# A change to a kernel

A Trainium2 kernel in Tile. Each change is traced through the code before it is run; then its result is given, and at the end why.

## The inputs

From the reference program:

~~~python
kernel_name = 'mk_conv_attn_hybrid_d4_conv_nhwc128_9c205d'
~~~

The reference program's inputs, by name, type and shape:

~~~text
x: float32 [8, 56, 56, 128]
L0_conv_w_in: float32 [128, 128]
L0_conv_b_in: float32 [128]
L0_conv_dw_w: float32 [128, 1, 3, 3]
L0_conv_dw_b: float32 [128]
L0_conv_bn_g: float32 [128]
L0_conv_bn_b: float32 [128]
L0_conv_bn_m: float32 [128]
L0_conv_bn_v: float32 [128]
L0_conv_w_off: float32 [128, 72]
L0_conv_b_off: float32 [72]
L0_conv_w_msk: float32 [128, 36]
L0_conv_b_msk: float32 [36]
L0_conv_w_out: float32 [128, 128]
L0_conv_b_out: float32 [128]
L0_conv_ln1_g: float32 [128]
L0_conv_ln1_b: float32 [128]
L0_conv_w_fc1: float32 [128, 512]
L0_conv_b_fc1: float32 [512]
L0_conv_w_fc2: float32 [512, 128]
L0_conv_b_fc2: float32 [128]
L0_conv_ln2_g: float32 [128]
L0_conv_ln2_b: float32 [128]
L0_conv_gamma1: float32 [128]
L0_conv_gamma2: float32 [128]
L2_attn_W_k: float32 [128, 128]
L2_attn_W_q: float32 [128, 128]
L2_attn_W_v: float32 [128, 128]
L2_attn_W_o: float32 [128, 128]
L2_ffn_gate_w: float32 [64, 128]
L2_ffn_gate_b: float32 [64]
L2_ffn_weight1: float32 [64, 129, 512]
L2_ffn_weight2: float32 [64, 513, 128]
L3_attn_w_in: float32 [384, 128]
L3_attn_w_out: float32 [128, 128]
L3_attn_b_out: float32 [128]
L3_attn_ln_w: float32 [128]
L3_ffn_gate_w: float32 [64, 128]
L3_ffn_gate_b: float32 [64]
L3_ffn_weight1: float32 [64, 129, 512]
L3_ffn_weight2: float32 [64, 513, 128]
~~~

## The kernel

This version passes the check below. Parts that the changes do not touch are left out, as marked.

~~~python
from contextlib import ExitStack
import concourse.bass as bass
import concourse.tile as tile
from concourse import mybir
from concourse._compat import with_exitstack
from concourse.masks import make_identity
F32 = mybir.dt.float32
I32 = mybir.dt.int32
AF = mybir.ActivationFunctionType
ALU = mybir.AluOpType
AX = mybir.AxisListType
PSUM = bass.MemoryType.PSUM
DRAM = bass.MemoryType.DRAM
NB, IH, IW, C = 8, 56, 56, 128
S = IH * IW
T = 112
NT = S // T
GT = 4
NG = NT // GT
QC = GT * T
# ... lines 21 to 36 left out
E, HID, EG = 64, 512, 4
# ... lines 38 to 40 left out
TG, NTT = 4, NB * S // 128
QB, NJ = 512, S // 512
REST = S - NJ * QB
# ... lines 44 to 92 left out
def transpose_group(nc, k, ps, tag, dst, src, copy):
    p = ps.tile([128, GT, T], F32, tag=tag, name="p_tr")
    for i in range(GT):
        nc.tensor.transpose(p[:, i, :], src[:, i, :], k.ident[:T, :T])
    copy(dst, p.rearrange("p a b -> p (a b)"))
def conv_layer(tc, k, x, w, z):
    nc = tc.nc
    n_batch = x.shape[0]
    with ExitStack() as ctx:
        cp = ctx.enter_context(tc.tile_pool(name="l0c", bufs=1))
        dp = ctx.enter_context(tc.tile_pool(name="l0d", bufs=1, space=DRAM))
# ... lines 104 to 115 left out
        q.w1 = cp.tile([C, R4], F32, name="w1")
        nc.sync.dma_start(q.w1, w["w_fc1"])
        q.w2 = cp.tile([C, 4, C], F32, name="w2")
        nc.sync.dma_start(q.w2, w["w_fc2"].rearrange("(f p) c -> p f c", p=128))
        q.b1 = col(nc, cp, w["b_fc1"], "b1")
        q.b_out = col(nc, cp, w["b_out"], "b_out")
        q.b2 = col(nc, cp, w["b_fc2"], "b2")
# ... lines 123 to 133 left out
        with ExitStack() as pre:
            ip = pre.enter_context(tc.tile_pool(name="l0i", bufs=1))
# ... lines 136 to 175 left out
            hp = pre.enter_context(tc.tile_pool(name="l0h", bufs=2))
# ... lines 177 to 345 left out
def sample_near(tc, k, q, n_batch):
    nc = tc.nc
    with ExitStack() as ctx:
        bp = ctx.enter_context(tc.tile_pool(name="snb", bufs=1))
        op = ctx.enter_context(tc.tile_pool(name="sno", bufs=1))
        xp = ctx.enter_context(tc.tile_pool(name="snx", bufs=3))
        hp = ctx.enter_context(tc.tile_pool(name="snh", bufs=1))
        rp = ctx.enter_context(tc.tile_pool(name="snr", bufs=2))
        wp = ctx.enter_context(tc.tile_pool(name="snw", bufs=2))
        ps = ctx.enter_context(tc.tile_pool(name="sns", bufs=4, space=PSUM))
        pst = ctx.enter_context(tc.tile_pool(name="snt", bufs=2, space=PSUM))
        psp = ctx.enter_context(tc.tile_pool(name="snp", bufs=2, space=PSUM))
        WS = KP * GRP + SW * GRP - (PX - 1) * GRP
# ... lines 359 to 365 left out
        def weights(n):
            nc.gpsimd.memset(windows[:, :, :, : 5 * GRP], 0.0)
            for r0 in range(0, PH, 2):
# ... lines 369 to 392 left out
                for p in range(NP):
                    i, j = p // 3, p % 3
                    pr = rp.tile([T, 2 * PX, 3, 3 * GRP], F32, name="pr")[:, : n_r * PX]
# ... lines 396 to 405 left out
        def turn(t):
            first = t * WS - (t // PX * SW + t % PX) * GRP
# ... lines 408 to 411 left out
            copy = nc.vector.tensor_copy if t % 3 == 2 else nc.scalar.copy
# ... lines 413 to 438 left out
        def finish(n, r, xt, zt):
            p = ps.tile([C, QC], F32, tag="m", name="p_y")
            nc.tensor.matmul(
                p,
                q.w_out,
                smp[:, r * GT : (r + 1) * GT].rearrange("p t a -> p (t a)"),
                start=True,
                stop=True,
            )
            yT = wp.tile([C, QC], F32, name="yT")
            nc.scalar.activation(yT, p, AF.Identity, bias=q.b_out)
            yield from mlp(tc, k, q, wp, ps, n, r, yT, xt, zt)
# ... lines 451 to 454 left out
        drain([weights(0)])
# ... lines 456 to 529 left out
    nc.scalar.activation(mT, p, AF.Identity, bias=q.b2)
# ... lines 531 to 538 left out
def sample_any(tc, k, q, x, n):
    nc = tc.nc
    with ExitStack() as ctx:
        bp = ctx.enter_context(tc.tile_pool(name="sab", bufs=1))
        wp = ctx.enter_context(tc.tile_pool(name="saw", bufs=1))
        ps = ctx.enter_context(tc.tile_pool(name="sap", bufs=6, space=PSUM))
        idx = bp.tile([T, NT, GP], I32, name="idx")
        wt = bp.tile([T, NT, GP, 4], F32, name="wt4")
        with tc.tile_pool(name="sac", bufs=1) as tp:
            corner_table(tc, k, q, x, n, tp, ps)
        with tc.tile_pool(name="saa", bufs=1) as tp:
# ... lines 550 to 590 left out
def corner_table(tc, k, q, x, n, bp, ps):
# ... lines 592 to 596 left out
    xp = bp.tile([C, XPAD], F32, name="xp")
# ... lines 598 to 616 left out
    for i in range(PT):
# ... lines 618 to 631 left out
        src = p.rearrange("p c (g d) -> p g c d", g=GRP)
# ... lines 633 to 653 left out
    py = bp.tile([T, 1], F32, name="py")
# ... lines 655 to 683 left out
    at = bp.tile([T, 2, NT, GP], F32, name="at")
# ... lines 685 to 724 left out
def whiten_layer(tc, k, z, y):
    nc = tc.nc
    n_half = -(-WCOLS // WSTEP) // 2
    first = (0, -WHALF % WSTEP)
# ... lines 729 to 731 left out
    with ExitStack() as ctx:
        bp = ctx.enter_context(tc.tile_pool(name="l1b", bufs=1))
        wp = ctx.enter_context(tc.tile_pool(name="l1w", bufs=3))
        sp = ctx.enter_context(tc.tile_pool(name="l1s", bufs=2))
        ps = ctx.enter_context(tc.tile_pool(name="l1p", bufs=3, space=PSUM))
# ... lines 737 to 749 left out
        for h in range(2):
            rows = slice(h * WB, (h + 1) * WB)
# ... lines 752 to 813 left out
        for _ in range(WITER):
# ... lines 815 to 834 left out
        for c in range(0, WHALF, WC):
# ... lines 836 to 848 left out
            for h in range(2):
                k_, off = divmod(h * WHALF + c, IW * C)
# ... lines 851 to 857 left out
def load_tokens(nc, dst, src):
    nc.sync.dma_start(dst, src.rearrange("(t p) c -> p t c", p=T))
# ... lines 860 to 875 left out
def attention_keys(tc, k, w, yv, kT_out, va_out, low, bias, small, sels):
    nc = tc.nc
    n_b = yv.shape[0]
    with ExitStack() as ctx:
        cp = ctx.enter_context(tc.tile_pool(name="akc", bufs=1))
        zero = cp.tile([128, S], F32, name="zero")
        nc.gpsimd.memset(zero, 0.0)
        for sel in sels:
            rows = sel.rearrange("(r s) o -> r (s o)", s=S)
            for a in range(0, n_b * E, 128):
                nc.scalar.dma_start(rows[a : a + 128], zero)
        bp = ctx.enter_context(tc.tile_pool(name="akb", bufs=2))
        ps = ctx.enter_context(tc.tile_pool(name="akp", bufs=6, space=PSUM))
        vas = []
        for i in range(2):
            va = cp.tile([128, 2, KT, 4, 32], F32, name=f"va{i}")
# ... lines 892 to 897 left out
        for n in range(n_b):
# ... lines 899 to 914 left out
            kT = bp.tile([128, 2, S], F32, name="kT", bufs=1)
# ... lines 916 to 931 left out
            va = vas[n % 2]
# ... lines 933 to 963 left out
        nc.vector.tensor_scalar(bias, low, 1.0, None, ALU.subtract)
# ... lines 965 to 969 left out
def first_rows(nc, pool):
    first = pool.tile([128, 2], F32, name="first")
    nc.gpsimd.memset(first[:E, :1], 0.0)
    nc.gpsimd.memset(first[E:, :1], float(S))
    nc.gpsimd.iota(
        first[:, 1:],
        pattern=[[0, 1]],
        base=0,
        channel_multiplier=S,
# ... lines 979 to 993 stand in the diff
    yield "any"
    idx = wp.tile([128, 8], mybir.dt.uint32, name="idx")
    nc.vector.max_index(idx, best, pr)
    ntop = wp.tile([128, 1], F32, name="ntop")
    nc.vector.tensor_scalar(ntop, best[:, :1], -1.0, None, ALU.mult)
    for _ in range(pause):
        yield "any"
    tots = wp.tile([128, parts], F32, name="tots")
    for i in range(parts):
        some = pr[:, i * n : (i + 1) * n]
        nc.scalar.activation(
            some, some, AF.Exp, bias=ntop, accum_out=tots[:, i : i + 1]
        )
        if pause:
            yield "any"
    vals = wp.tile([128, 8], F32, name="vals")
    nc.scalar.activation(vals, best, AF.Exp, bias=ntop)
    at = wp.tile([128, 2, 8], F32, name="at")
# ... lines 1012 to 1036 left out
        for _ in range(min(pause, 2)):
# ... lines 1038 to 1056 left out
    for _ in range(1 + pause):
# ... lines 1058 to 1060 left out
    for j in range(8):
# ... lines 1062 to 1069 left out
        if pause and j % 2:
            yield "any"
    nc.vector.tensor_reduce(pool, got.rearrange("p j c -> p c j"), AX.X, ALU.add)
    if pause:
        yield "any"
# ... lines 1075 to 1077 left out
    nc.vector.tensor_copy(x_out, p)
    if not pause:
        yield from spread_values()
# ... lines 1081 to 1098 stand in the diff
        psa = ctx.enter_context(tc.tile_pool(name="ata", bufs=1, space=PSUM))
# ... lines 1100 to 1105 stand in the diff
        for g in range(2):
            for j in range(4):
                a = 64 * g + DK * j
                nc.sync.dma_start(wo[32 * j : 32 * j + DK, g], w.wo[a : a + DK])
# ... lines 1110 to 1136 stand in the diff
                va.rearrange("p t j d -> p (t j d)"),
                va_in[n, g, :, c * QB : c * QB + tiles * 128],
            )
            keys[n, g, c] = kT, va
        def key_tile(n, g, t, j):
            kT = keys[n, g, t // 4][0]
            m = min(128, S - 128 * t)
            a = t % 4 * 128
            return kT[32 * j : 32 * j + 32, a : a + m]
# ... lines 1146 to 1148 left out
        def scores(b, i):
            kind, ts = b.steps[i]
            q = keys[b.n, b.g, b.j][0]
            width = q.shape[1]
            m = min(128, S - 128 * ts[0])
            ss = [pss.tile([128, 2, QB], F32, tag="s", name="p_s") for _ in range(2)]
            for u, t in enumerate(ts):
                for j in range(4):
# ... lines 1157 to 1159 left out
                        q[32 * j : 32 * j + 32],
                        start=True,
                        stop=True,
# ... lines 1163 to 1174 stand in the diff
                return
# ... lines 1176 to 1182 stand in the diff
                nc.vector.transpose(
                    x[:, :, a, 2 * h : 2 * h + 2].rearrange("p q h b f -> p (h b) q f"),
                    e.rearrange("p h (b q f) -> p (h b) q f", b=4, q=4),
# ... lines 1186 to 1192 stand in the diff
                if {u, v} == {2, 3}:
                    nc.gpsimd.tensor_copy(dst, src)
                else:
                    nc.sync.dma_start(dst, src)
            for u in range(4):
                r = slice(32 * u, 32 * u + 32)
                nc.gpsimd.tensor_copy(into[r, u], x[r, u])
        def weighted(b, i, av):
            kind, ts = b.steps[i]
            es = exps.pop((b, i))
            width = keys[b.n, b.g, b.j][0].shape[1]
            m = min(128, S - 128 * ts[0])
            for u, t in enumerate(ts):
                for j in range(4):
                    nc.tensor.matmul(
# ... lines 1208 to 1211 left out
                        stop=(i == len(b.steps) - 1 and u == len(ts) - 1),
                    )
        def transposed_sums(b, i):
            yt = turned.pop((b, i))
            p = psm.tile([128, QB], F32, tag="a", name="p_t")
            for c in range(4):
                if c == 2:
                    yield
                for j in range(4):
                    nc.tensor.matmul(
                        p[32 * j : 32 * j + 32, : QB // 2],
                        value_tile(b.n, b.g, 4 * b.j + c, j),
                        yt[:, :, :, j, c].rearrange("p q a f -> p a q f"),
                        start=(c == 0),
                        stop=(c == 3),
                    )
            add(b, i // 2, p[:, : QB // 2], [i % 2])
        def add(b, c, p, halves):
            if (b.n, b.g, c) not in accs:
                accs[b.n, b.g, c] = ap.tile([128, QB], F32, name="acc"), set()
            acc, begun = accs[b.n, b.g, c]
            some = begun & set(halves)
            assert some in (set(), set(halves))
            to = acc[:, halves[0] * (QB // 2) : (halves[-1] + 1) * (QB // 2)]
            if some:
                nc.vector.tensor_tensor(to, to, p, ALU.add)
            else:
                nc.vector.tensor_copy(to, p)
# ... lines 1240 to 1248 stand in the diff
                rows = slice(c * QB, c * QB + width)
# ... lines 1250 to 1256 stand in the diff
                nc.vector.transpose(x.rearrange("p b d -> p (b d)"), acc)
                r = wp.tile([128, QB // 32], F32, name="r")[:, : width // 32]
                nc.vector.reciprocal(r, x[:, :, DK])
# ... lines 1260 to 1266 left out
                yield "any"
                yield "any"
                yield "pe"
                p = psm.tile([128, 4, C], F32, tag="a", name="p_o")[:m, :nt]
                for i in range(nt):
                    nc.tensor.matmul(
                        p[:, i], acc[:, i * m : (i + 1) * m], wo[:, g], start=True, stop=True
                    )
                nc.vector.tensor_tensor(tg, tg, p, ALU.add)
# ... lines 1276 to 1282 stand in the diff
                st = wp.tile([128, 4, 6], F32, name="st")
                mv = wp.tile([128, 4, 2], F32, name="mv")
                for i in range(nt):
                    nc.vector.bn_stats(st[:m, i], tg[:, i])
# ... lines 1287 to 1291 left out
                yield "any"
                yield "any"
                yield "any"
# ... lines 1295 to 1297 left out
                yield "any"
                xn = wp.tile([128, 4, C], F32, tag="xn", name="xn")[:m, :nt]
                for i in range(nt):
                    nc.scalar.activation(
                        xn[:, i],
                        tg[:, i],
                        AF.Identity,
                        bias=ms[:, i : i + 1],
                        scale=rs[:, i : i + 1],
                    )
                yield "any"
                yield "pe"
                p = psm.tile([128, QB], F32, tag="a", name="p_xt")[:, :width]
# ... lines 1311 to 1314 left out
                xT = wp.tile([C, QB], F32, name="xT")[:, :width]
                nc.scalar.copy(xT, p)
                yield "any"
                yield "pe"
                e = slice(E * h, E * h + E)
# ... lines 1320 to 1333 stand in the diff
                return False
            used = wants[0] == "pe"
            try:
                wants[0] = next(later[0])
            except StopIteration:
                later.pop(0)
                wants[0] = "any"
            return used
        def ready(at):
            return pend and at - pend[0][0] >= LAG
        line = [(b, i) for b in steps for i in range(len(b.steps))]
        for c in (0, NJ, 1, 2):
            load(0, 0, c)
# ... lines 1347 to 1352 stand in the diff
            if in_part in (4, 8, 12):
                load(b.n, b.g, 3 + in_part // 4 - 1)
            if in_part in (64, 70, 76, 82) and (b.n, b.g) != parts[-1]:
                nxt = parts[parts.index((b.n, b.g)) + 1]
                load(*nxt, (0, NJ, 1, 2)[(in_part - 64) // 6])
# ... lines 1358 to 1360 left out
            want = later and wants[0] == "pe"
            if half:
                next(half.pop(), None)
                turn_taken = True
                go_on(False)
            elif ready(at) and not (turn_taken and want):
                half.append(transposed_sums(*pend.pop(0)[1]))
                next(half[0])
                go_on(False)
            else:
                turn_taken = False
                go_on(True)
            if i == 0:
                av = psa.tile([128, QB], F32, tag="av", name="av")
            weighted(b, i, av)
# ... lines 1376 to 1389 stand in the diff
            if ends and ends[0][0] <= at and not any(
# ... lines 1391 to 1431 stand in the diff
        nc.tensor.transpose(
            p[:, i].rearrange("p j d -> p (j d)"),
            av_sb[:, i * T : (i + 1) * T],
# ... lines 1435 to 1438 left out
    nc.vector.tensor_tensor(
        att[:, c * GT : (c + 1) * GT, 64 * g : 64 * g + 64].rearrange(
            "p i (j d) -> p i j d", j=4
        ),
        p[:, :, :, :DK],
# ... lines 1444 to 1450 stand in the diff
        wp = ctx.enter_context(tc.tile_pool(name="anw", bufs=3))
        pss = ctx.enter_context(tc.tile_pool(name="ans", bufs=2, space=PSUM))
        psa = ctx.enter_context(tc.tile_pool(name="ana", bufs=2, space=PSUM))
        psm = ctx.enter_context(tc.tile_pool(name="anm", bufs=2, space=PSUM))
        kT = bp.tile([128, S], F32, name="kT")
# ... lines 1456 to 1462 stand in the diff
        nc.gpsimd.memset(top, 0.0)
        n = S // 8
        for t in range(NT):
            for j in range(4):
                rows = slice(32 * j, 32 * j + DK)
                for c in range(4):
                    p = pss.tile([T, 2, 512], F32, tag="s", name="p_max")
                    for u in range(2):
                        a = (2 * c + u) * n
                        nc.tensor.matmul(
                            p[:, u, :n],
                            qT[rows, t * T : (t + 1) * T],
                            kT[rows, a : a + n],
# ... lines 1476 to 1498 left out
        for c in range(NG):
            av = psa.tile([128, QC], F32, tag="av", name="av")
            for t, m in key_tiles():
                for jj in range(2):
                    s = pss.tile([128, 2, 512], F32, tag="s", name="p_s")
                    for u in range(2):
                        rows = slice(32 * (2 * jj + u), 32 * (2 * jj + u) + 32)
# ... lines 1506 to 1528 left out
    nc.vector.tensor_reduce(top, pr, AX.X, ALU.max, negate=True)
    tot = wp.tile([E, 1], F32, name="tot")
    nc.scalar.activation(pr, pr, AF.Exp, bias=top, accum_out=tot)
# ... lines 1532 to 1537 left out
def route(tc, k, t_sb, gate_w, gate_b, pool_out, sel_out):
    nc = tc.nc
    with ExitStack() as ctx:
        bp = ctx.enter_context(tc.tile_pool(name="rtb", bufs=1))
        wp = ctx.enter_context(tc.tile_pool(name="rtw", bufs=2))
        ps = ctx.enter_context(tc.tile_pool(name="rtp", bufs=4, space=PSUM))
        ps1 = ctx.enter_context(tc.tile_pool(name="rtp1", bufs=1, space=PSUM))
        xn = bp.tile([T, NT, C], F32, name="xn")
        xT = bp.tile([C, S], F32, name="xT")
        norm_and_transpose(nc, k, wp, ps, "m", t_sb, xn, xT)
        pr = bp.tile([E, S], F32, name="pr")
        for c in range(NG):
            cols = slice(c * QC, (c + 1) * QC)
            p = ps.tile([E, QC], F32, tag="m", name="p_g")
            nc.tensor.matmul(p, gate_w, xT[:, cols], start=True, stop=True)
            nc.vector.tensor_scalar(pr[:, cols], p, gate_b, None, ALU.add)
        sel = bp.tile([E, S], F32, name="sel")
        select_tokens(nc, wp, pr, sel)
        nc.sync.dma_start(sel_out, sel)
        acc = ps1.tile([C, E], F32, name="acc")
        for g in range(NG):
            p = ps.tile([T, GT, E], F32, tag="m", name="p_sel")
            for i in range(GT):
                t = g * GT + i
                nc.tensor.transpose(
                    p[:, i], sel[:, t * T : (t + 1) * T], k.ident[:E, :E]
                )
            sT = wp.tile([T, GT, E], F32, name="sT")
            nc.scalar.copy(sT, p)
            for i in range(GT):
                t = g * GT + i
                nc.tensor.matmul(
                    acc, xn[:, t], sT[:, i], start=(t == 0), stop=(t == NT - 1)
                )
        out = wp.tile([C, E], F32, name="pooled")
        nc.vector.tensor_copy(out, acc)
        nc.sync.dma_start(pool_out, out)
def spread(tc, t_sb, sel_in, out_in):
    nc = tc.nc
    with ExitStack() as ctx:
        bp = ctx.enter_context(tc.tile_pool(name="spb", bufs=1))
        ps = ctx.enter_context(tc.tile_pool(name="spp", bufs=3, space=PSUM))
# ... lines 1580 to 1583 left out
        for g in range(NG):
# ... lines 1585 to 1590 left out
            tiles = slice(g * GT, (g + 1) * GT)
# ... lines 1592 to 1595 left out
        bp = ctx.enter_context(tc.tile_pool(name="lcb", bufs=1))
        wp = ctx.enter_context(tc.tile_pool(name="lcw", bufs=3))
        ps = ctx.enter_context(tc.tile_pool(name="lcp", bufs=4, space=PSUM))
# ... lines 1599 to 1633 left out
def context_weights(tc, k, w, pool, ctx_in, max_in):
    nc = tc.nc
    n_b = ctx_in.shape[0]
    cw = pool.tile([C, C], F32, name="cw")
    with ExitStack() as ctx:
        bp = ctx.enter_context(tc.tile_pool(name="cwb", bufs=1))
        ps = ctx.enter_context(tc.tile_pool(name="cwp", bufs=1, space=PSUM))
        parts = bp.tile([C, n_b, C + 1], F32, name="parts")
# ... lines 1642 to 1647 left out
        nc.scalar.activation(tops, tops, AF.Exp, bias=top)
# ... lines 1649 to 1671 left out
def linear_attention(tc, k, w, cw, t_sb, xT_in):
    nc = tc.nc
    G = GT * H3
    with ExitStack() as ctx:
        bp = ctx.enter_context(tc.tile_pool(name="lab", bufs=1))
        wp = ctx.enter_context(tc.tile_pool(name="law", bufs=3))
        ps = ctx.enter_context(tc.tile_pool(name="lap", bufs=6, space=PSUM))
# ... lines 1679 to 1681 left out
        for g in range(NG):
# ... lines 1683 to 1700 left out
            qT = wp.tile([C, QC], F32, name="qT")
# ... lines 1702 to 1720 left out
def pieces(lo, n):
    out = []
    while n:
        b, at = divmod(lo, S)
        m = min(n, S - at)
        out.append((b, at, m))
        lo, n = lo + m, n - m
    return out
def staggered(gens):
    flight = []
    for g in gens:
        flight.append(g)
        advance(flight, len(flight))
    while flight:
        advance(flight, len(flight))
# ... lines 1736 to 1761 stand in the diff
        for g in gs:
            self.fetch1(g)
            self.fetch2(g)
def expert_layer(tc, k, weights, x, out, between=None):
    nc = tc.nc
    n_b = out.shape[0]
    n_g = E // EG
    with ExitStack() as ctx:
        ctx.enter_context(tc.manual_schedule(engines=None))
        cp = ctx.enter_context(tc.tile_pool(name="elc", bufs=1))
        hp = ctx.enter_context(tc.tile_pool(name="elh", bufs=3))
        ps = ctx.enter_context(tc.tile_pool(name="elp", bufs=2, space=PSUM))
        o_all = cp.tile([128, n_g, C], F32, name="o_all")
        hs, hTs = {}, {}
        b1s, b2s = {}, {}
        def biases(g):
            es = slice(g * EG, g * EG + EG)
            b1s[g] = hp.tile([EG, HID], F32, name="b1")
            nc.scalar.dma_start(b1s[g], weights.weight1[es, C, :])
# ... lines 1781 to 1787 stand in the diff
                nc.tensor.matmul(p[r], x[:, g * EG + i], w1[:, i], start=True, stop=False)
            nc.tensor.matmul(p, k.rows4, b1, start=False, stop=True)
            hs[g] = hp.tile([128, HID], F32, name="h")
            nc.scalar.activation(hs[g], p, AF.Gelu)
        def turned(g):
            h = hs.pop(g)
            p = ps.tile([128, 4, 128], F32, tag="t", name="p_ht")
            for f in range(4):
                nc.tensor.transpose(p[:, f], h[:, f * 128 : (f + 1) * 128], k.ident)
# ... lines 1797 to 1803 stand in the diff
                for i in range(EG):
                    r = slice(32 * i, 32 * i + 32)
                    nc.tensor.matmul(
                        p[r], hT[:, f, r], w2[:, i, f], start=(f == 0), stop=False
                    )
            nc.tensor.matmul(p, k.rows4, b2, start=False, stop=True)
# ... lines 1810 to 1812 left out
        for i in range(n_g + 2):
            if i < n_g:
                hidden(i)
                if i + 2 < n_g:
                    weights.fetch1(i + 2)
# ... lines 1818 to 1837 left out
def spread_group(nc, pool, p, g, sel_in, oe):
    at = 0
# ... lines 1840 to 1843 left out
    for b, a, m in runs:
        rows = slice(E * (b % 2), E * (b % 2) + E)
# ... lines 1846 to 1848 left out
    for i in range(TG):
        b = (g * TG + i) * 128 // S
        rows = slice(E * (b % 2), E * (b % 2) + E) if len(runs) == 1 else slice(0, 2 * E)
# ... lines 1852 to 1870 left out
def bounded_sums(tc, k, w, t, sel_in, oe_in, qT_out, total):
    nc = tc.nc
    with ExitStack() as ctx:
        bp = ctx.enter_context(tc.tile_pool(name="bsb", bufs=1))
        sp = ctx.enter_context(tc.tile_pool(name="bss", bufs=3))
        wp = ctx.enter_context(tc.tile_pool(name="bsw", bufs=3))
        ps = ctx.enter_context(tc.tile_pool(name="bsp", bufs=3, space=PSUM))
# ... lines 1878 to 1886 left out
        def group(g):
            tg = t[:, g * TG : (g + 1) * TG]
# ... lines 1889 to 1947 left out
            qT = wp.tile([C, TG * 128], F32, name="qT", bufs=2)
# ... lines 1949 to 1955 left out
        bp = ctx.enter_context(tc.tile_pool(name="owb", bufs=1))
        ps = ctx.enter_context(tc.tile_pool(name="owp", bufs=1, space=PSUM))
# ... lines 1958 to 1987 left out
):
    nc = tc.nc
    gate_w, gate_b = gate
    HT = 2 * S // 128
    with ExitStack() as ctx:
        bp = ctx.enter_context(tc.tile_pool(name="orb", bufs=1))
        sp = ctx.enter_context(tc.tile_pool(name="ors", bufs=1))
        pp = ctx.enter_context(tc.tile_pool(name="orr", bufs=2))
        wp = ctx.enter_context(tc.tile_pool(name="orw", bufs=3))
        ps = ctx.enter_context(tc.tile_pool(name="orp", bufs=4, space=PSUM))
        ps2 = ctx.enter_context(tc.tile_pool(name="orq", bufs=2, space=PSUM))
        first = first_rows(nc, bp)
        prs = {}
# ... lines 2001 to 2003 left out
        def group(g):
            cols = slice(g * TG * 128, (g + 1) * TG * 128)
            qT = wp.tile([C, TG, 128], F32, name="qT", bufs=4)
# ... lines 2007 to 2019 left out
            tg = t[:, g * TG : (g + 1) * TG]
# ... lines 2021 to 2053 left out
            for b, a, m in pieces(g * TG * 128, TG * 128):
                if b // 2 not in prs:
                    prs[b // 2] = pp.tile([128, S], F32, name="pr")
# ... lines 2057 to 2060 left out
                nc.scalar.activation(
# ... lines 2062 to 2064 left out
                    bias=gate_b[r],
# ... lines 2066 to 2084 left out
def last_spread(tc, k, t, sel_in, oe_in, out):
    nc = tc.nc
    ov = flat_tiles(out)
    with ExitStack() as ctx:
        sp = ctx.enter_context(tc.tile_pool(name="lss", bufs=3))
        ps = ctx.enter_context(tc.tile_pool(name="lsp", bufs=6, space=PSUM))
        bp = ctx.enter_context(tc.tile_pool(name="lsb", bufs=1))
        oe = load_experts(nc, bp, oe_in)
        def group(g):
            tg = t[:, g * TG : (g + 1) * TG]
# ... lines 2095 to 2101 left out
    with tc.tile_pool(name="kbp", bufs=1, space=PSUM) as ps:
# ... lines 2103 to 2137 left out
def token_layers(tc, k, a, y, out):
    nc = tc.nc
    n_b = out.shape[0]
    with ExitStack() as ctx:
        cp = ctx.enter_context(tc.tile_pool(name="tlc", bufs=1))
        dp = ctx.enter_context(tc.tile_pool(name="tld", bufs=1, space=DRAM))
        t_a = dp.tile([n_b, S, C], F32, name="t_a")
        t_b = dp.tile([n_b, S, C], F32, name="t_b")
        t_c = dp.tile([n_b, S, C], F32, name="t_c")
        kT_d = dp.tile([n_b, 2, 128, S], F32, name="kT_d")
        va_d = dp.tile([n_b, 2, 128, KT * 128], F32, name="va_d")
# ... lines 2149 to 2151 left out
        sel_f = [dp.tile([n_b * E * S, 1], F32, name=f"sel_d{i}") for i in range(2)]
        sel_d = [
            a.rearrange("(n e s) o -> n e (s o)", n=n_b, e=E) for a in sel_f
        ]
        pool_d = [dp.tile([n_b, C, E], F32, name=f"pool_d{i}") for i in range(2)]
        oe_d = [dp.tile([n_b, E, C], F32, name=f"oe_d{i}") for i in range(2)]
        w = Consts()
        with (
            tc.tile_pool(name="tlp", bufs=2, space=PSUM) as ps,
            tc.tile_pool(name="tlr", bufs=1) as rp,
        ):
# ... lines 2163 to 2172 left out
            gates = [
                gate_weights(
                    nc, k, cp, rp, ps, a[f"L{i}_ffn_gate_w"], a[f"L{i}_ffn_gate_b"], f"gate{i}"
# ... lines 2176 to 2183 left out
        with tc.tile_pool(name="tlk", bufs=1) as rp:
# ... lines 2185 to 2187 left out
        yv = y.rearrange("n h w c -> n (h w) c")
        low = cp.tile([128, 1], F32, name="low")
        bias = cp.tile([128, 1], F32, name="bias")
        small = cp.tile([1, 1], I32, name="small")
        attention_keys(tc, k, w, yv, kT_d, va_d, low, bias, small, sel_f)
        qT_d = dp.tile([C, n_b * S], F32, name="qT_d")
# ... lines 2194 to 2229 stand in the diff
                total = up.tile([C, C + 1], F32, name="total")
                bounded_sums(tc, k, w, t, sel_d[0], oe_d[0], qT_d, total)
                cw2 = up.tile([C, 2 * C], F32, name="cw2")
                output_weights(tc, k, w, total, cw2)
                outputs_and_routes(
                    tc, k, w, cw2, gates[1], t, qT_d, t_p, sel_f[1], x, weights
                )
        with both.Else():
            for m in range(n_b // 2):
                nc.sync.dma_start(pairs[m], t_q[m])
            with tc.For_i(0, n_b) as n:
                with tc.tile_pool(name="tok2", bufs=1) as up:
                    tn = up.tile([T, NT, C], F32, name="t")
                    load_tokens(nc, tn, t_a[n])
                    spread(tc, tn, sel_d[0][n], oe_d[0][n])
                    nc.sync.dma_start(t_b[n].rearrange("(t p) c -> p t c", p=T), tn)
                    linear_context(tc, k, w, tn, xT_d[n], ctx_d[n], max_d[n])
            with tc.tile_pool(name="tok5", bufs=1) as up:
                cw = context_weights(tc, k, w, up, ctx_d, max_d)
                with tc.For_i(0, n_b) as n:
# ... lines 2250 to 2253 left out
                    gw, gb = gates[1]
# ... lines 2255 to 2262 left out
def conv_attn_hybrid_kernel(ctx, tc, a, out):
    cp = ctx.enter_context(tc.tile_pool(name="const", bufs=1))
    dp = ctx.enter_context(tc.tile_pool(name="between", bufs=1, space=DRAM))
    n_b = a["x"].shape[0]
# ... lines 2267 to 2287 left out
_OUT = ((NB, IH, IW, C), "float32")
def kernel(**inputs):
# ... lines 2290 to 2300 left out
    shape, dtype = _OUT
# ... lines 2302 to 2308 left out
~~~

## The check

Each version is built for the chip and then run in the instruction-level simulator with its race detector on. The run must end, and the outputs must be finite and agree with the reference within bounds. A version can fail by a data race, a semaphore race, a deadlock, NaN or inf, wrong values, a read of memory that it has not written, or a refusal by the build. The simulator fills memory that was never written with NaN and refuses most reads of bytes that still belong to an earlier tile. Tile gives a tile its slot at its first write; tiles of one tag take their slots in the order in which the code first writes them, while other ready work may be reordered; a deadlock over slots is found when the kernel is built.

## Change 1, to the kernel above

~~~diff
--- before.py
+++ after.py
@@ -979,15 +979,13 @@
         allow_small_or_imprecise_dtypes=True,
     )
     return first
-def choose(nc, k, wp, sp, ps, first, pr, m, rows, sel_out, x_out, pause=0):
+def choose(
+    nc, k, wp, sp, ps, first, pr, m, rows, sel_out, x_out, pause=0, bests=None
+):
     parts = 4 if pause else 1
     n = S // parts
     best = wp.tile([128, 8], F32, name="best")
-    if pause:
-        bests = wp.tile([128, parts, 8], F32, name="bests")
-        for i in range(parts):
-            nc.vector.max(bests[:, i], pr[:, i * n : (i + 1) * n])
-            yield "any"
+    if bests is not None:
         nc.vector.max(best, bests.rearrange("p a b -> p (a b)"))
     else:
         nc.vector.max(best, pr)
@@ -1081,18 +1079,18 @@
 class Block:
     def __init__(self, n, g, j, steps):
         self.n, self.g, self.j, self.steps = n, g, j, steps
-def attend(tc, k, w, bias, y, kT_in, va_in, t_out, gate, pool_out, sel_out):
+def attend(
+    tc, k, w, bias, y, kT_in, va_in, t_out, gate, xr, sel_out, room, room2, first_loads
+):
     nc = tc.nc
     n_b = y.shape[0]
     gate_w, gate_b = gate
     yf = y.rearrange("n h w c -> n (h w) c")
     with ExitStack() as ctx:
         ctx.enter_context(tc.manual_schedule(engines=None))
-        kp = ctx.enter_context(tc.tile_pool(name="atk", bufs=9))
+        kp = ctx.enter_context(tc.tile_pool(name="atk", bufs=2))
         bp = ctx.enter_context(tc.tile_pool(name="atb", bufs=1))
-        ep = ctx.enter_context(tc.tile_pool(name="ate", bufs=6))
-        xp = ctx.enter_context(tc.tile_pool(name="atx", bufs=2))
-        yp = ctx.enter_context(tc.tile_pool(name="aty", bufs=3))
+        vp = ctx.enter_context(tc.tile_pool(name="atv", bufs=1))
         ap = ctx.enter_context(tc.tile_pool(name="atc", bufs=13))
         wp = ctx.enter_context(tc.tile_pool(name="atw", bufs=1))
         pss = ctx.enter_context(tc.tile_pool(name="ats", bufs=3, space=PSUM))
@@ -1100,6 +1098,21 @@
         psm = ctx.enter_context(tc.tile_pool(name="atm", bufs=1, space=PSUM))
         dp = ctx.enter_context(tc.tile_pool(name="atd", bufs=1, space=DRAM))
         half_way = [dp.tile([S, C], F32, name=f"t_h{i}") for i in range(2)]
+        big = room.rearrange("p a b -> p (a b)")
+        def cut(ap, n):
+            return [ap[:, i : i + n] for i in range(0, ap.shape[1], n)]
+        squares = cut(big[:, : 5 * 8 * QB], 8 * QB)
+        kTs = cut(big[:, 5 * 8 * QB :], QB)
+        es_at = cut(room2[:, : 6 * 2 * QB], 2 * QB)
+        vas = cut(room2[:, 6 * 2 * QB :], QB)
+        more = vp.tile([128, (len(kTs) - len(vas)) * QB], F32, name="vas")
+        vas += cut(more, QB)
+        turns = {"x": (squares[:2], []), "y": (squares[2:], [])}
+        turns.update({"e": (es_at, []), "kT": (kTs, []), "va": (vas, [])})
+        def slot(name):
+            all_, used = turns[name]
+            used.append(None)
+            return all_[(len(used) - 1) % len(all_)]
         first = first_rows(nc, bp)
         wo = bp.tile([128, 2, C], F32, name="wo")
         nc.gpsimd.memset(wo, 0.0)
@@ -1110,27 +1123,30 @@
         parts = [(n, g) for n in range(n_b) for g in range(2)]
         steps = []
         for n, g in parts:
+            last = (n, g) == parts[-1]
             for j in range(NJ):
                 own = [("own", [t]) for t in (*range(4 * j, 4 * j + 4), KT - 1)]
                 others = [(j + d) % NJ for d in range(1, 4 if 2 * j < NJ else 3)]
+                if last:
+                    others = range(j + 1, NJ)
                 us = [2 * c + u for c in others for u in range(2)]
                 kinds = []
                 for i, u in enumerate(us):
                     kinds += [("off", [2 * u]), ("off", [2 * u + 1])]
-                    while len(own) * len(us) > 5 * (len(us) - 1 - i):
+                    while len(others) > 1 and len(own) * len(us) > 5 * (len(us) - 1 - i):
                         kinds.append(own.pop(0))
-                steps.append(Block(n, g, j, kinds))
-                if j == 2:
+                steps.append(Block(n, g, j, kinds + own))
+                if j == (0 if last else 2):
                     kinds = [("own", list(range(t, t + 8))) for t in range(0, KT - 1, 8)]
                     steps.append(Block(n, g, NJ, kinds + [("own", [KT - 1])]))
         keys, accs, exps, later, pend = {}, {}, {}, [], []
         def load(n, g, c):
             if c < NJ:
-                kT = kp.tile([128, QB], F32, name="kT")
-                va = kp.tile([128, 4, 4, 32], F32, name="va")
+                kT = slot("kT")
+                va = slot("va").rearrange("p (t j d) -> p t j d", t=4, j=4)
             else:
-                kT = kp.tile([128, REST], F32, name="kTr", bufs=2)
-                va = kp.tile([128, 1, 4, 32], F32, name="var", bufs=2)
+                kT = kp.tile([128, REST], F32, name="kTr")
+                va = kp.tile([128, 1, 4, 32], F32, name="var")
             m, tiles = kT.shape[1], va.shape[1]
             nc.sync.dma_start(kT, kT_in[n, g, :, c * QB : c * QB + m])
             nc.sync.dma_start(
@@ -1163,12 +1179,16 @@
                     )
             es = []
             for s in ss:
-                e = ep.tile([128, 2, QB], F32, name="e")
+                e = slot("e").rearrange("p (h f) -> p h f", h=2)
                 cols = slice(0, len(ts) * width)
                 nc.scalar.activation(e[:m, :, cols], s[:m, :, cols], AF.Exp, bias=bias[:m])
                 es.append(e)
             exps[b, i] = es
         turned = {}
+        def square(name):
+            return slot(name).rearrange(
+                "p (q a h b f) -> p q a h b f", q=4, a=2, h=4, b=4
+            )
         def turn(b, i):
             kind, (t, *_) = b.steps[i]
             if kind != "off":
@@ -1176,7 +1196,7 @@
             es = exps[b, i]
             a = t % 2
             if a == 0:
-                x = xp.tile([128, 4, 2, 4, 4, 32], F32, name="x")
+                x = square("x")
                 turned[b, t // 2] = x
             x = turned[b, t // 2]
             for h, e in enumerate(es):
@@ -1186,7 +1206,7 @@
                 )
             if a == 0:
                 return
-            into = yp.tile([128, 4, 2, 4, 4, 32], F32, name="y")
+            into = square("y")
             turned[b, t // 2] = into
             for u, v in MOVES:
                 dst, src = into[32 * v : 32 * v + 32, u], x[32 * u : 32 * u + 32, v]
@@ -1240,9 +1260,15 @@
             begun |= set(halves)
         def finish(n, g):
             h = n % 2
+            last = (n, g) == parts[-1]
+            queue = nc.scalar if last else nc.sync
             if g and h == 0:
                 prs[n // 2] = bp.tile([128, S], F32, name="pr")
-            for c in range(NJ + 1):
+            if g and h:
+                bests = bp.tile([128, NJ + 1, 8], F32, name="bests")
+            for c in (0, NJ, *range(1, NJ)) if last else range(NJ + 1):
+                while last and not summed(c):
+                    yield "any"
                 width = min(QB, S - c * QB)
                 m = min(128, width)
                 nt = width // m
@@ -1250,7 +1276,7 @@
                 t_sb = wp.tile([128, 4, C], F32, name="t", bufs=2)
                 tg = t_sb[:m, :nt]
                 src = half_way[h][rows] if g else yf[n, rows]
-                nc.sync.dma_start(tg, src.rearrange("(i p) c -> p i c", p=m))
+                queue.dma_start(tg, src.rearrange("(i p) c -> p i c", p=m))
                 acc = accs.pop((n, g, c))[0]
                 x = wp.tile([128, QB // 32, 32], F32, tag="xn", name="turned")
                 x = x[:, : width // 32]
@@ -1276,7 +1302,7 @@
                 yield "any"
                 at = slice(h * S + c * QB, h * S + c * QB + width)
                 dst = t_out[n // 2][at] if g else half_way[h][rows]
-                nc.sync.dma_start(dst.rearrange("(i p) c -> p i c", p=m), tg)
+                queue.dma_start(dst.rearrange("(i p) c -> p i c", p=m), tg)
                 if not g:
                     continue
                 pr = prs[n // 2]
@@ -1320,14 +1346,28 @@
                 p = psm.tile([128, QB], F32, tag="a", name="p_g")[e, :width]
                 nc.tensor.matmul(p, gate_w, xT, start=True, stop=True)
                 nc.vector.tensor_scalar(pr[e, rows], p, gate_b[e], None, ALU.add)
+                if h:
+                    nc.vector.max(bests[:, c], pr[:, rows])
             if g and h:
                 m = n // 2
-                out = wp.tile([C, 2, E], F32, name="pooled")
                 yield from choose(
-                    nc, k, wp, bp, psm, first, prs.pop(m), m, t_out[m], sel_out, out, 4
-                )
-                nc.sync.dma_start(pool_out[2 * m : 2 * m + 2].rearrange("n c e -> c n e"), out)
-        prs, ends = {}, []
+                    nc,
+                    k,
+                    wp,
+                    bp,
+                    psm,
+                    first,
+                    prs.pop(m),
+                    m,
+                    t_out[m],
+                    sel_out,
+                    xr[:, 2 * m : 2 * m + 2],
+                    0 if last else 4,
+                    bests,
+                )
+        prs, ends, ended = {}, [], set()
+        def summed(c):
+            return c in ended and not half and not any(x[1][1] // 2 == c for x in pend)
         wants = ["any"]
         def go_on(pe_free):
             if not later or (wants[0] == "pe" and not pe_free):
@@ -1347,6 +1387,7 @@
         scores(*line[0])
         turn(*line[0])
         av, in_part, turn_taken, half = None, 0, False, []
+        loads = list(first_loads)
         for at, (b, i) in enumerate(line):
             if b.j == 0 and i == 0:
                 in_part = 0
@@ -1376,14 +1417,19 @@
             kind, ts = b.steps[i]
             if kind == "off" and ts[0] % 2:
                 pend.append((at, (b, ts[0] // 2)))
+            last = (b.n, b.g) == parts[-1]
             if i == len(b.steps) - 1:
+                if last:
+                    ended.add(b.j)
                 if b.j < NJ:
                     add(b, b.j, av, [0, 1])
                 else:
                     acc = ap.tile([128, REST], F32, name="acc_r", bufs=3)
                     nc.vector.tensor_copy(acc, av[:, :REST])
                     accs[b.n, b.g, NJ] = acc, None
-                if b.j == NJ - 1:
+                if last and b.j == 0:
+                    later.append(finish(b.n, b.g))
+                if b.j == NJ - 1 and not last:
                     ends.append((at + 4, b.n, b.g))
             if at + 1 < len(line):
                 turn(*line[at + 1])
@@ -1391,41 +1437,46 @@
                 (x[1][0].n, x[1][0].g) == ends[0][1:] for x in pend
             ) and not half:
                 later.append(finish(*ends.pop(0)[1:]))
-        for _, x in pend:
-            half.append(transposed_sums(*x))
-        for x in half:
-            for _ in x:
-                pass
-        for _, n, g in ends:
-            later.append(finish(n, g))
+            if last and b.j in (NJ - 2, NJ - 1):
+                go_on(not half)
+                squared = b.j == NJ - 1 or i > max(
+                    x for x, step in enumerate(b.steps) if step[0] == "off"
+                )
+                if squared and not pend and not half and len(loads) > 2:
+                    loads.pop(0)()
+        assert not pend and not half and not ends
         while later:
             go_on(True)
-def attend_any(tc, k, w, yv, kT_in, va_in, t_out, gate_w, gate_b, pool_out, sel_out):
+            if loads:
+                loads.pop(0)()
+        while loads:
+            loads.pop(0)()
+def attend_any(
+    tc, k, w, yv, kT_in, va_in, t_out, gate_w, gate_b, pool_out, sel_out, room
+):
     nc = tc.nc
     n_b = yv.shape[0]
+    t, att = room[:T, :NT], room[:T, NT : 2 * NT]
+    qT = room.rearrange("p a b -> p (a b)")[:, 2 * NT * C : 2 * NT * C + S]
     with tc.For_i(0, n_b) as n:
-        with tc.tile_pool(name="tok1", bufs=1) as tp:
-            t = tp.tile([T, NT, C], F32, name="t")
-            load_tokens(nc, t, yv[n])
-            with ExitStack() as ctx:
-                bp = ctx.enter_context(tc.tile_pool(name="aab", bufs=1))
-                wp = ctx.enter_context(tc.tile_pool(name="aaw", bufs=2))
-                att = bp.tile([T, NT, C], F32, name="att")
-                for g in range(2):
-                    attention_any(tc, k, w, kT_in[n, g], va_in[n, g], att, g)
-                psm = ctx.enter_context(tc.tile_pool(name="aam", bufs=2, space=PSUM))
-                for g in range(NG):
-                    tiles = slice(g * GT, (g + 1) * GT)
-                    aT = wp.tile([C, QC], F32, name="aT")
-                    transpose_group(nc, k, psm, "m", aT, att[:, tiles], nc.scalar.copy)
-                    p = psm.tile([T, GT, C], F32, tag="m", name="p_o")
-                    for i in range(GT):
-                        nc.tensor.matmul(
-                            p[:, i], aT[:, i * T : (i + 1) * T], w.wo, start=True, stop=True
-                        )
-                    nc.vector.tensor_tensor(t[:, tiles], t[:, tiles], p, ALU.add)
-            nc.sync.dma_start(t_out[n].rearrange("(t p) c -> p t c", p=T), t)
-            route(tc, k, t, gate_w, gate_b, pool_out[n], sel_out[n])
+        load_tokens(nc, t, yv[n])
+        with ExitStack() as ctx:
+            wp = ctx.enter_context(tc.tile_pool(name="aaw", bufs=2))
+            for g in range(2):
+                attention_any(tc, k, w, kT_in[n, g], va_in[n, g], att, qT, g)
+            psm = ctx.enter_context(tc.tile_pool(name="aam", bufs=2, space=PSUM))
+            for g in range(NG):
+                tiles = slice(g * GT, (g + 1) * GT)
+                aT = wp.tile([C, QC], F32, name="aT")
+                transpose_group(nc, k, psm, "m", aT, att[:, tiles], nc.scalar.copy)
+                p = psm.tile([T, GT, C], F32, tag="m", name="p_o")
+                for i in range(GT):
+                    nc.tensor.matmul(
+                        p[:, i], aT[:, i * T : (i + 1) * T], w.wo, start=True, stop=True
+                    )
+                nc.vector.tensor_tensor(t[:, tiles], t[:, tiles], p, ALU.add)
+        nc.sync.dma_start(t_out[n].rearrange("(t p) c -> p t c", p=T), t)
+        route(tc, k, t, gate_w, gate_b, pool_out[n], sel_out[n])
 def divide(nc, k, wp, psm, av_sb, att, g, c):
     p = psm.tile([T, GT, 4, 32], F32, tag="m", name="p_av")
     for i in range(GT):
@@ -1444,7 +1495,7 @@
         r.unsqueeze(3).to_broadcast([T, GT, 4, DK]),
         ALU.mult,
     )
-def attention_any(tc, k, w, kT_in, va_in, att, g):
+def attention_any(tc, k, w, kT_in, va_in, att, qT, g):
     nc = tc.nc
     with ExitStack() as ctx:
         bp = ctx.enter_context(tc.tile_pool(name="anb", bufs=1))
@@ -1456,7 +1507,6 @@
         nc.sync.dma_start(kT, kT_in)
         va = bp.tile([128, KT, 4, 32], F32, name="va")
         nc.sync.dma_start(va.rearrange("p t j d -> p (t j d)"), va_in)
-        qT = bp.tile([128, S], F32, name="qT")
         nc.vector.tensor_scalar(qT, kT, w.one16, None, ALU.subtract)
         part = bp.tile([T, NT, 4, 4], F32, name="part")
         top = bp.tile([T, NT, 4, 32], F32, name="top")
@@ -1736,26 +1786,22 @@
 def flat_tiles(ap):
     return ap.rearrange("n s c -> (n s) c").rearrange("(i p) c -> p i c", p=128)
 class Weights:
-    def __init__(self, nc, pool, weight1, weight2):
-        self.nc, self.pool = nc, pool
+    def __init__(self, nc, room, weight1, weight2):
+        self.nc = nc
         self.weight1, self.weight2 = weight1, weight2
-        self.w1, self.w2 = {}, {}
-        for g in range(2):
-            self.w1[g] = pool.tile([C, EG, HID], F32, name="w1")
-            self.w2[g] = pool.tile([128, EG, 4, C], F32, name="w2")
+        n = EG * HID
+        r = [room[:, i * n : (i + 1) * n] for i in range(4)]
+        self.w1 = [x.rearrange("p (e h) -> p e h", e=EG) for x in r[:2]]
+        self.w2 = [x.rearrange("p (e f c) -> p e f c", e=EG, f=4) for x in r[2:]]
     def fetch1(self, g):
-        if g not in self.w1:
-            self.w1[g] = self.pool.tile([C, EG, HID], F32, name="w1")
         self.nc.sync.dma_start(
-            self.w1[g],
+            self.w1[g % 2],
             self.weight1[g * EG : g * EG + EG, :C, :].rearrange("e d h -> d e h"),
         )
     def fetch2(self, g):
-        if g not in self.w2:
-            self.w2[g] = self.pool.tile([128, EG, 4, C], F32, name="w2")
         for i in range(EG):
             self.nc.sync.dma_start(
-                self.w2[g][:, i],
+                self.w2[g % 2][:, i],
                 self.weight2[g * EG + i, :HID, :].rearrange("(f p) o -> p f o", p=128),
             )
     def begin(self, gs=range(2)):
@@ -1781,7 +1827,7 @@
             b2s[g] = hp.tile([EG, C], F32, name="b2", bufs=5)
             nc.scalar.dma_start(b2s[g], weights.weight2[es, HID, :])
         def hidden(g):
-            w1, b1 = weights.w1.pop(g), b1s.pop(g)
+            w1, b1 = weights.w1[g % 2], b1s.pop(g)
             p = ps.tile([128, HID], F32, tag="h", name="p_h")
             for i in range(EG):
                 r = slice(32 * i, 32 * i + 32)
@@ -1797,7 +1843,7 @@
             hTs[g] = hp.tile([128, 4, 128], F32, name="hT")
             nc.vector.tensor_copy(hTs[g], p)
         def result(g):
-            w2, b2 = weights.w2.pop(g), b2s.pop(g)
+            w2, b2 = weights.w2[g % 2], b2s.pop(g)
             hT = hTs.pop(g)
             p = ps.tile([128, C], F32, tag="o", name="p_o")
             for f in range(4):
@@ -2194,36 +2240,68 @@
         t_q = [dp.tile([2 * S, C], F32, name=f"t_q{i}") for i in range(n_b // 2)]
         t_p = [dp.tile([2 * S, C], F32, name=f"t_p{i}") for i in range(n_b // 2)]
         pairs = t_a.rearrange("(m h) s c -> m (h s) c", h=2)
+        tp = ctx.enter_context(tc.tile_pool(name="tlt", bufs=1))
+        t = tp.tile([128, NTT, C], F32, name="t_all")
+        xr = tp.tile([C, n_b, E], F32, name="xr")
+        room2 = tp.tile([128, 4 * EG * HID], F32, name="room2")
+        weights = Weights(nc, room2, a["L2_ffn_weight1"], a["L2_ffn_weight2"])
+        def tokens(m, h):
+            at, n = 49 * m + 25 * h, 25 - h
+            nc.sync.dma_start(
+                t[:, at : at + n],
+                t_q[m].rearrange("(i p) c -> p i c", p=128)[:, 25 * h : 25 * h + n],
+            )
+        first_loads = [
+            lambda m=m, h=h: tokens(m, h) for m in range(n_b // 2 - 1) for h in range(2)
+        ] + [lambda g=g: weights.begin([g]) for g in range(2)]
         taken = nc.values_load(small[0:1, 0:1], min_val=0, max_val=1)
         with tc.If(taken > 0) as both:
-            attend(tc, k, w, bias, y, kT_d, va_d, t_q, gates[0], pool_d[0], sel_f[0])
+            attend(
+                tc,
+                k,
+                w,
+                bias,
+                y,
+                kT_d,
+                va_d,
+                t_q,
+                gates[0],
+                xr,
+                sel_f[0],
+                t,
+                room2,
+                first_loads,
+            )
         with both.Else():
             gw, gb = gates[0]
-            attend_any(tc, k, w, yv, kT_d, va_d, t_a, gw, gb[:E], pool_d[0], sel_d[0])
+            attend_any(
+                tc,
+                k,
+                w,
+                yv,
+                kT_d,
+                va_d,
+                t_a,
+                gw,
+                gb[:E],
+                pool_d[0],
+                sel_d[0],
+                t,
+            )
             for m in range(n_b // 2):
                 nc.sync.dma_start(t_q[m], pairs[m])
-        tp = ctx.enter_context(tc.tile_pool(name="tlt", bufs=1))
-        t = tp.tile([128, NTT, C], F32, name="t_all")
-        x = tp.tile([C, E, 32], F32, name="x")
+            nc.sync.dma_start(xr, pool_d[0].rearrange("n c e -> c n e"))
+            for f in first_loads:
+                f()
+        qp = ctx.enter_context(tc.tile_pool(name="tlx", bufs=1))
+        x = qp.tile([C, E, 32], F32, name="x")
         nc.gpsimd.memset(x, 0.0)
-        xr = tp.tile([C, n_b, E], F32, name="xr")
-        nc.sync.dma_start(xr, pool_d[0].rearrange("n c e -> c n e"))
         nc.vector.tensor_copy(x[:, :, :n_b], xr.rearrange("c n e -> c e n"))
-        def some_tokens(g):
-            m, h = divmod(g, 2)
-            if m < n_b // 2:
-                at, n = 49 * m + 25 * h, 25 - h
-                nc.sync.dma_start(
-                    t[:, at : at + n],
-                    t_q[m]
-                    .rearrange("(i p) c -> p i c", p=128)[:, 25 * h : 25 * h + n],
-                )
-        with tc.tile_pool(name="tle", bufs=2) as ep:
-            weights = Weights(nc, ep, a["L2_ffn_weight1"], a["L2_ffn_weight2"])
-            weights.begin()
-            expert_layer(tc, k, weights, x, oe_d[0], some_tokens)
-        fp = ctx.enter_context(tc.tile_pool(name="tlf", bufs=2))
-        weights = Weights(nc, fp, a["L3_ffn_weight1"], a["L3_ffn_weight2"])
+        def last_tokens(i):
+            if i < 2:
+                tokens(n_b // 2 - 1, i)
+        expert_layer(tc, k, weights, x, oe_d[0], last_tokens)
+        weights = Weights(nc, room2, a["L3_ffn_weight1"], a["L3_ffn_weight2"])
         bounded = nc.values_load(fits[0:1, 0:1], min_val=0, max_val=1)
         with tc.If(bounded > 0) as both:
             with tc.tile_pool(name="tlu", bufs=1) as up:
~~~

### Trace

1. Hunks in order.
- `choose`: new `bests` argument. The internal `bests` and its yields go.
- `attend` signature and pools: `atk` bufs 9→2. `ate`, `atx`, `aty` are gone and `atv` is new. `room` and `room2` are cut by `cut` and handed out by `slot`.
- Step lists: the last part uses `range(j + 1, NJ)`, and its NJ block follows j=0.
- `load`, `e`, `x`, `y` take slots instead of pool tiles.
- `finish`: other queue and chunk order for the last part, `summed`, and `bests[:, c]`. `choose` now writes `xr`.
- Main loop: `ended`, early `finish`, `loads`, an extra `go_on`, an assert.
- `attend_any` and `attention_any`: `t`, `att`, `qT` are views of `room`.
- `Weights`: fixed views `w1[g % 2]`, `w2[g % 2]`.
- `token_layers`: `t`, `xr`, `room2` come before the If. `first_loads` and `last_tokens` are new.

2. Cuts. NTT = 8·3136/128 = 196, so `big` has 25088 floats per partition. `squares` takes 5·4096 = 20480, which is five. 4608 remain, giving nine kT slots of 512. `room2` has 4·4·512 = 8192. `es_at` takes 6·1024 = 6144, and 2048 remain, giving four va slots. `more` has (9−4)·512 = 2560, giving five more. The counts are x 2, y 3, e 6, kT 9, va 9, exactly the old bufs. The view shapes `(q a h b f)` = 4·2·4·4·32 = 4096 and `(t j d)` = 4·4·32 = 512 fit.

3. Space inside `attend`. Removed: 9·4096 + 6·4096 + 5·16384 = 143360 B. Added: 100352 + 32768 + 10240 = 143360 B. Beyond that come `xr` at 2048 B and `bests` at 224 B, less the old `bests` (128 B) and `pooled` (512 B), so about 1.6 KiB of growth. The constants and several `wp` tiles are left out, so no total can be formed. In the Else branch 135168 B now stand under `route`, whose printed big tiles are 14336 + 3·12544 = 51968 B. That makes 187136 B before constants and small tiles, against about 208 KiB (212992 B) usable per the Trainium skill's SBUF page. The total again cannot be formed, so some risk remains.

4. A pool slot waited for its release, while a hand-made slot is simply overwritten in program order. Which reads can come after the overwrite? Accesses to one tile are still tracked and ordered, so a race is not the danger. A stale read order is.
- kT/va: a part takes six. In the next part c=3, 4, 5 load at `in_part` 4, 8, 12 and reuse the previous part's c=0, 1, 2. Pending transposed sums at that time belong to block 5 and read `value_tile(..., 4 * b.j + c, j)`, chunk 5. The request order is unchanged, so this closes.
- In the last part j=0 needs chunks 1..5 in order. Its steps reach chunk 3 near step 10, chunk 4 near 15 and chunk 5 near 20. The loads at steps 4, 8, 12 precede them.
- e: two per step, popped by `weighted`. The rate is unchanged.

5. y slots in the last part. With j=0 there are ten `us`. The own insertion test `len(own)*10 > 5*(9-i)` fires at i=0, 2, 4, 6, 8, so y completions are spaced 3, 2, 3, 2. Normal parts with six `us` give 3, 3, 3, 3, 3, then 2 at the block edge. For a y whose odd step is s, the write comes at the end of iteration s−1. The fourth y reuses its slot at the end of iteration s−1+7 = s+6 at the tightest. The sums read it at s+LAG and s+LAG+1. Can `turn_taken and want` delay this? `finish(7,0)` wants "pe" once per chunk with at least three "any" steps between. One skip costs one iteration, and it hits a y preceded by spacing 2, whose next three spacings are 3, 2, 3, so its slot is free until s+7. Reads stay in time for LAG up to 5. LAG is in left-out lines. Inside each of the later blocks (eight, six, four `us`) the spacings are 3,3,2 or wider. Block 4 has four offs in a row and no y after them. This cannot be closed fully from the printed lines.

6. Coverage of sums. For j<c in the last part, block j supplies keys c to queries j, and its transposed sums supply keys j to queries c. Every pair is met once. Block 5 has only own steps. `kinds + own` carries the five own steps for j=4 and 5, where `len(others) > 1` is false. Elsewhere `own` is emptied by the loop, so nothing changes. The total is 25+4+21+17+13+9+5 = 94 steps, as before.

7. `summed(c)`: is chunk c complete when `finish` pops it? Chunk 0 gets no transposed sums. Chunk c gets them only from j<c, and they stand in `pend` or `half` until added. `ended.add` and `add` happen in one iteration with no `go_on` between. Closed by `not half and not any(x[1][1] // 2 == c for x in pend)`. Chunk NJ is ended by `b.j` = 6 and has its own accumulator. Accumulators: 6+6 ≤ 13. `finish(7,0)` enters `later` about four steps into the last part, before `finish(7,1)` is appended at step 24, so `half_way[1]` is written first.

8. PSUM tag "a" has one buffer. The extra call is `go_on(not half)`. A "pe" section runs only when no transposed sum holds `p`, and each section evacuates its tile before its next yield. Closed.

9. Assert at the end. The last pend item is appended at block 4, i=3, with ten iterations following. Two items need LAG plus about four iterations, so this holds for a LAG of up to 6. `add(b, 5, av, [0, 1])` then finds both halves begun.

10. Early loads. `tokens(m,h)` for m=0..2 write tiles 0..146, floats below 18816, inside `squares` and below the kT slots at 20480. They start only with every off step past, `pend` empty and `half` empty, and later `turn` calls return at `kind != "off"`. Weights enter `room2` only after the line loop, because `len(loads) > 2` holds the last two back. Their waits on e and va readers come from Tile. t_q[0..2] are written by finishes that came earlier. `last_tokens` loads tiles 147..195, so all 196 are written.

11. `bests`: 7·8 columns. `nc.vector.max(bests[:, c], pr[:, rows])` runs for all seven chunks when h is 1, and the h=0 half of `pr` was filled by the earlier `finish`. The smallest chunk has 64 columns. The eight maxima of the union are the same. With `pause=0`, `parts` is 1, and without `bests` the old maximum over `pr` serves. `xr[:, 2m:2m+2]` has the shape of the old `out`, and all four m are written. Else fills it by DMA.

12. Else branch. `qT` starts at 7168 and ends at 10304, clear of `t` (tiles 0..27) and `att` (28..55). All are written before they are read.

13. `Weights`. `fetch1(i + 2)` follows `hidden(i)`, so view i%2 is read first. The place of `fetch2` is left out. With two old buffers the same parity holds if it follows `result`. The L3 object shares `room2`, and its fetches come after the L2 expert layer in program order.

14. Weighing. No certain fault is found. The riskiest new access is the fourth y write into a rotated square before the transposed sums of the first, which would give wrong values. The 2,3,2 spacing leaves room up to LAG 5. Next come space and the unseen `fetch2`. The line that guards the early overwrite of the squares is `if squared and not pend and not half and len(loads) > 2`. The forecast is a pass.

Verdict before the run: it passes the check (chance of passing: 70 in 100).

### Result

The version passed the check.

## Why change 1 passed

A near version deadlocked:

~~~text
DeadlockException: Deadlock detected!
Tile p_g_63981 (needed by I-63982, InstMatmult from kernel.py::1347) is waiting for a slot of tag 'a' of pool 'atm' (bufs=1); all of that tag's slots are held by p_t_63967.
If the tiles on a line above must be live at the same time, raise bufs= for their tag or give some of them another tag.
  line 2383, in kernel: with tile.TileContext(nc) as tc:
~~~

From that version to this one:

~~~diff
--- before.py
+++ after.py
@@ -1439,5 +1439,5 @@
                 later.append(finish(*ends.pop(0)[1:]))
             if last and b.j in (NJ - 2, NJ - 1):
-                go_on(True)
+                go_on(not half)
                 squared = b.j == NJ - 1 or i > max(
                     x for x, step in enumerate(b.steps) if step[0] == "off"
@@ -1453,8 +1453,10 @@
             loads.pop(0)()
 def attend_any(
-    tc, k, w, yv, kT_in, va_in, t_out, gate_w, gate_b, pool_out, sel_out, t, att
+    tc, k, w, yv, kT_in, va_in, t_out, gate_w, gate_b, pool_out, sel_out, room
 ):
     nc = tc.nc
     n_b = yv.shape[0]
+    t, att = room[:T, :NT], room[:T, NT : 2 * NT]
+    qT = room.rearrange("p a b -> p (a b)")[:, 2 * NT * C : 2 * NT * C + S]
     with tc.For_i(0, n_b) as n:
         load_tokens(nc, t, yv[n])
@@ -1462,5 +1464,5 @@
             wp = ctx.enter_context(tc.tile_pool(name="aaw", bufs=2))
             for g in range(2):
-                attention_any(tc, k, w, kT_in[n, g], va_in[n, g], att, g)
+                attention_any(tc, k, w, kT_in[n, g], va_in[n, g], att, qT, g)
             psm = ctx.enter_context(tc.tile_pool(name="aam", bufs=2, space=PSUM))
             for g in range(NG):
@@ -1494,9 +1496,9 @@
         ALU.mult,
     )
-def attention_any(tc, k, w, kT_in, va_in, att, g):
+def attention_any(tc, k, w, kT_in, va_in, att, qT, g):
     nc = tc.nc
     with ExitStack() as ctx:
         bp = ctx.enter_context(tc.tile_pool(name="anb", bufs=1))
-        wp = ctx.enter_context(tc.tile_pool(name="anw", bufs=2))
+        wp = ctx.enter_context(tc.tile_pool(name="anw", bufs=3))
         pss = ctx.enter_context(tc.tile_pool(name="ans", bufs=2, space=PSUM))
         psa = ctx.enter_context(tc.tile_pool(name="ana", bufs=2, space=PSUM))
@@ -1506,5 +1508,4 @@
         va = bp.tile([128, KT, 4, 32], F32, name="va")
         nc.sync.dma_start(va.rearrange("p t j d -> p (t j d)"), va_in)
-        qT = bp.tile([128, S], F32, name="qT")
         nc.vector.tensor_scalar(qT, kT, w.one16, None, ALU.subtract)
         part = bp.tile([T, NT, 4, 4], F32, name="part")
@@ -2286,6 +2287,5 @@
                 pool_d[0],
                 sel_d[0],
-                t[:T, :NT],
-                t[:T, NT : 2 * NT],
+                t,
             )
             for m in range(n_b // 2):
~~~

The easiest place to break is the extra call at the end of an iteration in blocks `NJ - 2` and `NJ - 1` of the last part. `transposed_sums` takes `p_t` from pool `atm`, tag `a`, with `bufs=1`. It yields at `c == 2`, before the remaining matmuls and the `add` that reads the tile. While the generator sits in `half`, that single slot is held, and the instructions that would free it have not yet been traced.

`go_on(not half)` passes False in that state, so a step of `finish` that wants "pe" is put off and takes no second tile of the tag. "any" steps still advance. Once `half` is empty, the `add` has been emitted and the slot can be released before the next tile's first write.

The near version had `go_on(True)` there. Its message names the pair: `p_g`, the gate matmul of `finish`, waits for tag `a` while `p_t` holds it. The second half of `p_t` comes later in the code, and under `tc.manual_schedule(engines=None)` each engine issues its instructions in the order written, so it stays behind the waiting `p_g` matmul and the cycle cannot resolve. The rule comes from the stated slot behaviour, the `manual_schedule` in `attend` and the message. The other printed differences (`qT` moved into `room`, `anw` at three buffers) do not touch that tag.

On a chip. No chip run of this version is shown, and a pass in the simulator leaves that open.

The trace in hindsight. Step 8 decided it: it closes the one-buffer tag on `go_on(not half)` and on each section evacuating its tile before its next yield. The near run confirms the first half of that. Step 14 ranked the reuse of a y square as the riskiest access, not this one; that is a ranking, and no run shows the other. The recounts agree: 94 steps, spacings 3, 2, 3, 2, nine kT slots, 143360 B both ways. Steps 5 and 9 rested on the unprinted `LAG`, step 3 on left-out tiles, step 13 on the unseen place of `fetch2`. The pass settles those doubts for this version in the simulator.

To carry over. When a change adds another call that advances interleaved generators, check whether one of them is suspended holding the only slot of a PSUM tag. Where `manual_schedule` fixes the order, as here, the new call must then be barred from any section that takes a tile of that tag, unless `bufs=` is raised for the tag or some of the tiles get another tag.
